# A change to a kernel

A Trainium2 kernel in raw Bass. Each change is traced through the code before it is run; then its result is given, and at the end why.

## The inputs

From the reference program:

~~~python
kernel_name = 'mk_vit_tower_d1_tok_img4096_r4_8986f3'
~~~

The reference program's inputs, by name, type and shape:

~~~text
x: float32 [32, 128, 64, 2]
L0_tok_log_dt: float32 [128]
L0_tok_B: float32 [128, 64, 2]
L0_tok_inv_A_real: float32 [128, 64]
L0_tok_A_imag: float32 [128, 64]
L0_attn_Win: float32 [128, 1024]
L0_attn_bin: float32 [128]
L0_attn_ln1_w: float32 [4, 128]
L0_attn_ln1_b: float32 [4, 128]
L0_attn_phz_re: float32 [4, 128]
L0_attn_phz_im: float32 [4, 128]
L0_attn_lc_re: float32 [4, 128]
L0_attn_lc_im: float32 [4, 128]
L0_attn_sc_lin: float32 [4, 128]
L0_attn_ln2_w: float32 [4, 128]
L0_attn_ln2_b: float32 [4, 128]
L0_attn_W1: float32 [4, 512, 128]
L0_attn_b1: float32 [4, 512]
L0_attn_W2: float32 [4, 128, 512]
L0_attn_b2: float32 [4, 128]
L0_attn_lnl_w: float32 [128]
L0_attn_lnl_b: float32 [128]
L0_attn_Wout: float32 [1024, 128]
L0_attn_bout: float32 [1024]
L0_ffn_W_base: float32 [1024, 1024]
L0_ffn_b_base: float32 [1024]
L0_ffn_W_router: float32 [8, 1024]
L0_ffn_A: float32 [8, 16, 1024]
L0_ffn_B: float32 [8, 1024, 16]
~~~

## The kernel

This version passes the check below. Parts that the changes do not touch are left out, as marked.

~~~python
from contextlib import ExitStack
import concourse.bass as bass
from concourse import mybir
F32 = mybir.dt.float32
F32R = mybir.dt.float32r
U32 = mybir.dt.uint32
I32 = mybir.dt.int32
ALU = mybir.AluOpType
ACT = mybir.ActivationFunctionType
AX_X = mybir.AxisListType.X
P = 128
C, L = 32, 1024
H = 128
D = 128
NL = 4
FC = 4
A = L // P
GH = 8
NG = H // GH
PAIR = 2
NP = GH // PAIR
CH = 4
NCH = C // CH
T = CH * H
E, RK = 8, 16
ER = E * RK
AR = ER + E
# ... lines 28 to 37 left out
NPOW = 7
# ... lines 39 to 41 left out
def wait(eng, semaphore, value):
    if isinstance(value, int) and value <= 0:
        return
    eng.wait_ge(semaphore, value)
def plain(eng, ready):
    eng.nop(nofuse=True)
def steps(eng, body, n, unroll=2):
    for k in range(unroll):
        body(k, k % unroll)
    with eng.Fori(unroll, n - unroll, unroll) as i:
        for k in range(unroll):
            body(i + k, k)
    for k in range(n - unroll, n):
        body(k, k % unroll)
def tower_slots(eng, slot):
    def at(lay, t, lo, hi):
        def run(offset):
            if not lo <= t - offset < hi:
                return None
            return lay * NCH + (t - offset), (t - offset) % NCH, lay + (t - offset) // NCH
        slot(run)
    for t in range(NCH):
        at(0, t, 0, NCH)
    with eng.Fori(1, NL) as lay:
        for t in range(NCH):
            at(lay, t, -NCH, NCH)
    for t in range(NCH, NCH + 4):
        at(NL - 1, t, -NCH, NCH)
def build_program(nc, x1, x2, params, vecs_in, bin_in, win_t, w1_t, w2_t, wout_t, wbase_t, bbase_in,
                  ar_t, lora_b, k_spill, out):
    with ExitStack() as ctx:
        def sem(name):
            return ctx.enter_context(nc.semaphore(name))
        def held(stack, name, shape, dt=F32):
# ... lines 76 to 82 stand in the diff
        cos_s = held(ctx, "cos_s", [P, NL, H])
        sin_s = held(ctx, "sin_s", [P, NL, H])
        last_t = held(ctx, "last_t", [P, NL, D])
        vecs = held(ctx, "vecs", [P, NVEC])
        cols = held(ctx, "cols", [P, 20, NL])
        stat6 = held(ctx, "stat6", [P, 2, 2, CH, 6])
        mv = held(ctx, "mv", [P, 2, 2, CH, 2])
        vare = held(ctx, "vare", [P, 2, 2, CH])
        rstd = held(ctx, "rstd", [P, 2, 2, CH])
        powers = held(ctx, "powers", [P, 3, NL])
# ... lines 93 to 98 stand in the diff
        s1 = held(front, "s1", [P, H, A])
        s2 = held(front, "s2", [P, H, A])
        decay_pow = held(front, "decay_pow", [P, NPOW, H])
        turns = held(front, "turns", [P, H])
        iota_b = held(front, "iota_b", [P, H])
        x1b = held(front, "x1b", [P, 2, GH, C])
        x2b = held(front, "x2b", [P, 2, GH, C])
        angle = held(front, "angle", [P, GH, P])
        whole = held(front, "whole", [P, GH, P])
        decay = held(front, "decay", [P, GH, P])
# ... lines 109 to 127 stand in the diff
        act_s = held(tower, "act_s", [P, 2, CH, H])
# ... lines 129 to 135 left out
        w1c = held(tower, "w1c", [P, FC * P])
# ... lines 137 to 149 stand in the diff
        lg = held(ctx, "lg", [P, 2, E])
# ... lines 151 to 154 left out
        gated = held(ctx, "gated", [P, 2, ER])
        gh = held(ctx, "gh", [P, 2, H], F32R)
        gl = held(ctx, "gl", [P, 2, H], F32R)
# ... lines 158 to 161 left out
        mvf = held(ctx, "mvf", [P, 2, 2])
# ... lines 163 to 169 stand in the diff
        s_m1, s_m2, s_kp, s_ke = sem("s_m1"), sem("s_m2"), sem("s_kp"), sem("s_ke")
# ... lines 171 to 177 stand in the diff
            sem(n) for n in (
# ... lines 179 to 194 stand in the diff
        def big(i):
            return kt[:, 8 + i].rearrange("p a h -> p (a h)").rearrange("p (h a) -> p h a", a=A)
# ... lines 197 to 212 stand in the diff
                sp.dma_start(x2b[:, u], x2[:, bass.ds(q * GH, GH), :]).then_inc(s_x[u], 16)
            steps(sp, load_x, NG)
            sp.wait_ge(s_ke, H // PAIR)
            with sp.Fori(0, C) as c:
                sp.dma_start(k_spill[bass.ds(c, 1)].rearrange("o p a h -> p (o a) h"),
# ... lines 218 to 237 stand in the diff
            load_k(0, 0)
            def store(c, u):
                if not (isinstance(c, int) and c == C - 1):
                    load_k(c + 1, 1 - u)
                sp.wait_ge(o_out, c + 1)
                sp.dma_start(out[bass.ds(c * H, H), :], h1[:, u, :]).then_inc(o_st, 16)
            steps(sp, store, C)
            sp.wait_ge(o_st, 16 * C)
        @block.gpsimd
        def _(pool):
            g = nc.gpsimd
            g.memset(over_l[:], 1.0 / L)
            g.memset(ones[:], 1.0)
            for i, e in enumerate((-0.5, 0.5, -1.0)):
                g.memset(powers[:, i, :], e)
            g.memset(decay[:, :, 0:1], 1.0)
            g.iota(iota_b[:], [[1, H]], base=0, channel_multiplier=0, allow_small_or_imprecise_dtypes=True)
            g.iota(iota8[:], [[1, E]], base=0, channel_multiplier=0, allow_small_or_imprecise_dtypes=True)
            g.memset(ident[:], 0.0).then_inc(s_const, 1)
            pool.wait_ge(s_const, 1)
            g.affine_select(out=ident[:], in_=ident[:], compare_op=ALU.not_equal, fill=1.0, base=0,
                            pattern=[[-1, P]], channel_multiplier=1).then_inc(s_ident, 1)
            def make_decay(q, u):
                wait(pool, s_vand, q)
                for k in range(NPOW):
                    n = 1 << k
                    if k:
                        pool.wait_ge(s_decay, q * NPOW + k)
                    plain(pool, s_const)
                    g.tensor_tensor(decay[:, :, n:2 * n], decay[:, :, 0:n],
                                    decay_pow[:, k, bass.ds(q * GH, GH)].unsqueeze(2).broadcast_to([P, GH, n]),
                                    ALU.mult).then_inc(s_decay, 1)
            def make_m1(q, u):
                pool.wait_ge(s_x[u], (q - u) * 16 + 32)
                for p in range(NP):
                    wait(pool, s_kp, q * NP + p - 1)
                    plain(pool, s_const)
                    g.tensor_tensor(
                        m1[:, p % 2],
                        x1b[:, u, PAIR * p:PAIR * (p + 1), :].unsqueeze(2).broadcast_to([P, PAIR, A, C]),
                        s1[:, bass.ds(q * GH + PAIR * p, PAIR), :].unsqueeze(3).broadcast_to([P, PAIR, A, C]),
                        ALU.mult).then_inc(s_m1, 1)
            pool.wait_ge(s_setd, 3)
# ... lines 281 to 289 stand in the diff
                done[0] += 1
                ins.then_inc(s_pool, 1)
# ... lines 292 to 306 left out
            tt(ci, v(ZIM), inv, ALU.mult).then_inc(s_tab, 1)
            pool.wait_ge(s_tab, 1)
            pool.wait_ge(s_tanh, 1)
            rp = vand[:, 0, 0:NL, :]
            b1_, b2_, b3_, b4_ = vand[:, 0, NL:GH, :], vand[:, 1, 0:NL, :], vand[:, 1, NL:GH, :], decay[:, 0:NL, :]
            pool.wait_ge(s_kp, H // PAIR)
            g.memset(cos_t[:, :, 0:1], 1.0)
            g.memset(rp[:, :, 0:1], 1.0)
            step(g.memset(sin_t[:, :, 0:1], 0.0))
            step(g.tensor_copy(pc, cr))
# ... lines 317 to 349 left out
            step(tt(b1_, b1_, rp, ALU.mult))
# ... lines 351 to 357 stand in the diff
            pool.wait_ge(s_res, NCH)
            pool.wait_ge(s_spill, 16 * C)
            pool.wait_ge(s_last, 1)
# ... lines 361 to 371 left out
            def slot(run):
                if s0 := run(0):
                    k, n, lay = s0
                    rstd_of(k, 0, n % 2, s_mv1, s_ve1, s_rs1)
                if s1_ := run(1):
                    k, n, lay = s1_
                    pool.wait_ge(s_s, k + 1)
                    wait(pool, s_ss, k - 1)
                    plain(pool, s_const)
                    tt(us[:, n % 2], act_s[:, n % 2], sin_t[:, bass.ds(lay, 1), :].broadcast_to([P, CH, H]),
                       ALU.mult).then_inc(s_us, 1)
                if s2_ := run(2):
                    k, n, lay = s2_
                    rstd_of(k, 1, n % 2, s_mv2, s_ve2, s_rs2)
                if s0:
                    k, n, lay = s0
                    pool.wait_ge(s_xn1, k + 1)
                    plain(pool, s_const)
                    r = res[:, n * CH:(n + 1) * CH, :]
                    tt(r, r, last_t[:, bass.ds(lay, 1), :].broadcast_to([P, CH, D]), ALU.add).then_inc(s_hl, 1)
                if s1_:
                    k, n, lay = s1_
                    sc = scan_c[:, n % 2]
                    pool.wait_ge(s_sc, k + 1)
                    plain(pool, s_const)
                    tt(sc, sc, cos_s[:, bass.ds(lay, 1), :].broadcast_to([P, CH, H]), ALU.mult).then_inc(s_m1t, 1)
# ... lines 398 to 404 stand in the diff
                g.tensor_scalar(rsf[:, u, 0:1], mvf[:, u, 1:2], EPS, None, ALU.add).then_inc(f_ve, 1)
                pool.wait_ge(f_ve, c + 1)
                tt(rsf[:, u, 1:2], rsf[:, u, 0:1], powers[:, 0, 0:1], ALU.pow).then_inc(f_rs, 1)
            def front_bias(c, u):
# ... lines 409 to 415 stand in the diff
                more = not (isinstance(c, int) and c == C - 1)
# ... lines 417 to 425 left out
                tt(h1[:, u], h1[:, u], bbase[:], ALU.add).then_inc(o_hb, 1)
            steps(pool, last, C)
        @block.scalar
        def _(act):
            a = nc.scalar.activation
            act.wait_ge(s_setd, 1)
            a(sh, turns[:], ACT.Sin, scale=TWO_PI / 2)
            a(sn, turns[:], ACT.Sin, scale=TWO_PI).then_inc(s_seta, 1)
# ... lines 434 to 441 stand in the diff
            def evacuate(q, u):
                for p in range(NP):
                    act.wait_ge(s_kp, q * NP + p + 1)
# ... lines 445 to 450 stand in the diff
                if not (isinstance(q, int) and q == NG - 1):
# ... lines 452 to 463 stand in the diff
                act.wait_ge(s_proj, j + 1)
                wait(act, s_projt, j - 1)
                a(m1[:, u].rearrange("p h a c -> p (h a c)"), psum[:, u, :], ACT.Copy).then_inc(s_projb, 1)
            steps(act, project, NCH)
            act.wait_ge(s_lastp, 1)
            a(last_t[:].rearrange("p l d -> p (l d)"), psum[:, 6, :], ACT.Copy).then_inc(s_last, 1)
            act.wait_ge(s_spill, 16 * C)
            act.wait_ge(s_res, NCH)
            def vec(i):
                return vecs[:, bass.ds(i, 1)]
            def slot(run):
                if s3 := run(3):
                    k, n, lay = s3
                    wait(act, s_w2, k - 1)
# ... lines 478 to 496 left out
                if s2_ := run(2):
                    k, n, lay = s2_
                    act.wait_ge(s_tc, k + 1)
                    wait(act, s_w1, (k - 1) * FC)
# ... lines 501 to 528 stand in the diff
                more = not (isinstance(c, int) and c == C - 1)
                act.wait_ge(o_px, c + 1)
                wait(act, o_st, 16 * (c - 1))
                nc.scalar.copy(h1[:, u].rearrange("p (b n) -> p b n", b=2), psum[:, 2:4, :]).then_inc(o_h1, 1)
                if more:
                    front_z(c + 1, 1 - u)
# ... lines 535 to 544 stand in the diff
            v = nc.vector
# ... lines 546 to 634 left out
            dve.wait_ge(s_vecs, 16)
# ... lines 636 to 641 stand in the diff
                    ins = ts(angle[:, k, :], iota_b[:], turns[:, bass.ds(q * GH + k, 1)],
# ... lines 643 to 647 left out
                tt(angle[:], angle[:], whole[:], ALU.subtract).then_inc(s_angle, 1)
            def make_vand(q, u):
                dve.wait_ge(s_sin, q + 1)
# ... lines 651 to 659 stand in the diff
                       s2[:, bass.ds(q * GH + PAIR * p, PAIR), :].unsqueeze(3).broadcast_to([P, PAIR, A, C]),
                       ALU.mult).then_inc(s_m2, 1)
            dve.wait_ge(s_setd, 4)
            make_angles(0, 0)
            make_vand(0, 0)
            def group(q, u):
                more = not (isinstance(q, int) and q == NG - 1)
# ... lines 667 to 687 stand in the diff
                dve.wait_ge(s_stat, (j + 1) * CH)
                st = psum[:, 4 + u, 0:2 * CH]
                mean = mv[:, 0, u, :, 0]
# ... lines 691 to 727 left out
            def slot(run):
# ... lines 729 to 759 left out
                if s1_:
# ... lines 761 to 766 left out
                    tt(scan_s[:, n % 2], scan_s[:, n % 2], sin_s[:, bass.ds(lay, 1), :].broadcast_to([P, CH, H]),
# ... lines 768 to 789 stand in the diff
                plain(dve, s_const)
                v.bn_aggr(mvf[:, u], bsf[:, u]).then_inc(f_mv, 1)
            def front_norm(c, u):
                dve.wait_ge(f_rs, c + 1)
# ... lines 794 to 817 stand in the diff
                more = not (isinstance(c, int) and c == C - 1)
# ... lines 819 to 836 left out
                tt(gate[:, u, 2:3], top[:, u, 1:2], top[:, u, 0:1], ALU.subtract).then_inc(o_gd, 1)
# ... lines 838 to 845 stand in the diff
                v.reciprocal(gate[:, u, 5:6], gate[:, u, 4:5]).then_inc(o_rt, 1)
# ... lines 847 to 852 left out
                tt(wsel[:, u, 0], wsel[:, u, 0], wsel[:, u, 1], ALU.add).then_inc(o_wt, 1)
# ... lines 854 to 865 stand in the diff
# ... lines 866 to 868 left out
        def _(pe):
            mm = nc.tensor.matmul
# ... lines 871 to 878 stand in the diff
                    pe.wait_ge(s_m1, q * NP + p + 1)
                    pe.wait_ge(s_m2, q * NP + p + 1)
                    wait(pe, s_ke, (q - 1) * NP + p + 1)
                    for h in range(PAIR):
                        o = psum[:, p, h * A * C:(h + 1) * A * C]
                        w = vand[:, u, p * PAIR + h, :]
                        mm(o, w, m1[:, p % 2, h].rearrange("p a c -> p (a c)"), start=True, stop=False)
# ... lines 886 to 892 stand in the diff
# ... lines 893 to 897 left out
# ... lines 898 to 904 stand in the diff
                pe.wait_ge(s_projb, j + 1)
                for c in range(CH):
                    y = m1[:, u].rearrange("p h a c -> p (h a c)")[:, c * H:(c + 1) * H]
                    ins = nc.tensor.transpose(psum[:, 2 + u, c * D:(c + 1) * D], y, ident[:])
                ins.then_inc(s_projt, 1)
            steps(pe, project, NCH)
            pe.wait_ge(s_tab, 2)
            for k in range(NL):
                ins = nc.tensor.transpose(psum[:, 6, k * D:(k + 1) * D], vand[:, 0, NL + k, :], ident[:])
            ins.then_inc(s_lastp, 1)
            pe.wait_ge(s_res, NCH)
            pe.wait_ge(s_last, 1)
            def transposes(bank, src):
# ... lines 918 to 920 left out
            def slot(run):
# ... lines 922 to 946 left out
                if s3:
# ... lines 948 to 952 left out
                    ins.then_inc(s_w2, 1)
                if s2_:
                    k, n, lay = s2_
                    pe.wait_ge(s_xn2, k + 1)
# ... lines 957 to 989 stand in the diff
                for k in chunks:
                    for b in range(2):
                        cols_b = slice(b * 512, (b + 1) * 512)
                        mm(psum[:, 5 + b, :], xh[:, u, k, :], wbh[:, k, cols_b], start=(k == 0), stop=False)
                        mm(psum[:, 5 + b, :], xh[:, u, k, :], wbl[:, k, cols_b], start=False, stop=False)
# ... lines 995 to 1023 stand in the diff
                    mm(psum[:, 5 + b, :], gh[:, u], lbh[:, cols_b], start=False, stop=False)
                    mm(psum[:, 5 + b, :], gh[:, u], lbl[:, cols_b], start=False, stop=False)
                    ins = mm(psum[:, 5 + b, :], gl[:, u], lbh[:, cols_b], start=False, stop=True)
                ins.then_inc(o_fin, 1)
            steps(pe, last, C)
def kernel(x, L0_tok_log_dt, L0_tok_B, L0_tok_inv_A_real, L0_tok_A_imag, L0_attn_Win, L0_attn_bin, L0_attn_ln1_w,
# ... lines 1030 to 1046 left out
    quarter = np.repeat(np.array([0.25, 0.0], np.float32), P // 2)[:, None]
# ... lines 1048 to 1081 left out
~~~

## The check

Each version is built for the chip and then run in the instruction-level simulator with its race detector on. The run must end, and the outputs must be finite and agree with the reference within bounds. A version can fail by a data race, a semaphore race, a deadlock, NaN or inf, wrong values, a read of memory that it has not written, or a refusal by the build. The simulator fills memory that was never written with NaN and refuses most reads of bytes that still belong to an earlier tile. The race detector takes semaphore waits and drains, with what follows from them, as order. Queue order serves between TensorE's matmuls and transposes, except in the row-tile case below; on another engine it does not order a compute instruction's write after an earlier compute instruction's read, whatever the distance. It also counts as data races, when nothing orders them, two engines on one PSUM bank and 32-partition quadrant, reads included; two matmuls from different row tiles of one tiling mode into one bank and quadrant; and two Pool instructions in which different Q7 cores both read or both write the same 16 partitions, the cores being counted from each operand's start partition. A wait on an engine's compute instruction covers its earlier compute instructions. Most reads of SBUF or PSUM bytes last written under another tensor's name are refused, padding included.

## Change 1, to the kernel above

~~~diff
--- before.py
+++ after.py
@@ -76,7 +76,6 @@
             return stack.enter_context(nc.sbuf_tensor(name, shape, dt))
         res = held(ctx, "res", [P, C, D])
         ident = held(ctx, "ident", [P, P])
-        ident_r = held(ctx, "ident_r", [P, P], F32R)
         over_l = held(ctx, "over_l", [P, P])
         cos_t = held(ctx, "cos_t", [P, NL, H])
         sin_t = held(ctx, "sin_t", [P, NL, H])
@@ -93,6 +92,8 @@
         iota8 = held(ctx, "iota8", [P, E])
         warm = held(ctx, "warm", [P, 1])
         ones = held(ctx, "ones", [P, 1])
+        wmean = held(ctx, "wmean", [P, L])
+        armean = held(ctx, "armean", [P, AR])
         psum = ctx.enter_context(nc.psum_tensor("psum", [P, 8, 512], F32))
         front = ExitStack()
         kt = held(front, "kt", [P, C, A, H])
@@ -109,19 +110,16 @@
         vand = held(front, "vand", [P, 2, GH, P])
         m1 = held(front, "m1", [P, 2, PAIR, A, C])
         m2 = held(front, "m2", [P, 2, PAIR, A, C])
-        winc = held(front, "winc", [P, A, D])
         binb = held(front, "binb", [P, D])
         front.close()
         wbh = held(ctx, "wbh", [P, A, L], F32R)
         wbl = held(ctx, "wbl", [P, A, L], F32R)
         arc = held(ctx, "arc", [P, A, AR])
-        arh = held(ctx, "arh", [P, A, AR], F32R)
-        arl = held(ctx, "arl", [P, A, AR], F32R)
         lbh = held(ctx, "lbh", [P, L], F32R)
         lbl = held(ctx, "lbl", [P, L], F32R)
-        woh = held(ctx, "woh", [P, L], F32R)
-        wol = held(ctx, "wol", [P, L], F32R)
+        wo = held(ctx, "wo", [P, L])
         bbase = held(ctx, "bbase", [P, L])
+        wraw = held(ctx, "wraw", [P, 2, L])
         tower = ExitStack()
         xn1 = held(tower, "xn1", [P, 2, CH, D])
         xn2 = held(tower, "xn2", [P, 2, CH, D])
@@ -137,13 +135,10 @@
         w2c = held(tower, "w2c", [P, FC, D])
         dec = held(tower, "dec", [P, NL, CH, H])
         tower.close()
-        wraw = held(ctx, "wraw", [P, 2, L])
         xnf = held(ctx, "xnf", [P, 2, D])
         zf = held(ctx, "zf", [P, 2, H])
-        zh = held(ctx, "zh", [P, 2, H], F32R)
-        zl = held(ctx, "zl", [P, 2, H], F32R)
         kb = held(ctx, "kb", [P, 2, A, H])
-        xf = held(ctx, "xf", [P, A, H])
+        xf = held(ctx, "xf", [P, 2, A, H])
         xh = held(ctx, "xh", [P, 2, A, H], F32R)
         xl = held(ctx, "xl", [P, 2, A, H], F32R)
         h1 = held(ctx, "h1", [P, 2, L])
@@ -163,7 +158,7 @@
         rsf = held(ctx, "rsf", [P, 2, 2])
         s_vecs, s_par, s_win, s_bin = (sem(n) for n in ("s_vecs", "s_par", "s_win", "s_bin"))
         s_x = [sem("s_x0"), sem("s_x1")]
-        s_const, s_ident, s_identr = sem("s_const"), sem("s_ident"), sem("s_identr")
+        s_const, s_ident = sem("s_const"), sem("s_ident")
         s_dve, s_pool = sem("s_dve"), sem("s_pool")
         s_setd, s_seta = sem("s_setd"), sem("s_seta")
         s_angle, s_sin, s_decay, s_vand = sem("s_angle"), sem("s_sin"), sem("s_decay"), sem("s_vand")
@@ -171,7 +166,7 @@
         s_wmean, s_winc = sem("s_wmean"), sem("s_winc")
         s_sq, s_red, s_stat, s_wvar, s_wr = sem("s_sq"), sem("s_red"), sem("s_stat"), sem("s_wvar"), sem("s_wr")
         s_proj, s_projb, s_projt, s_res = sem("s_proj"), sem("s_projb"), sem("s_projt"), sem("s_res")
-        s_dvew = sem("s_dvew")
+        s_dvew, s_half, s_sum = sem("s_dvew"), sem("s_half"), sem("s_sum")
         s_spill = sem("s_spill")
         (s_bn1, s_mv1, s_ve1, s_rs1, s_xn1, s_ta, s_s, s_us, s_uc, s_sc, s_ss, s_m1t, s_m2t, s_m, s_hl, s_tb,
          s_h1, s_bn2, s_mv2, s_ve2, s_rs2, s_xn2, s_tc, s_z, s_w1, s_hid, s_w2, s_y, s_td, s_h2, s_wl) = (
@@ -179,16 +174,15 @@
                 "bn1", "mv1", "ve1", "rs1", "xn1_ready", "ta", "s_ready", "us", "uc", "sc", "ss", "m1t", "m2t",
                 "m_ready", "hl", "tb", "h1_done", "bn2", "mv2", "ve2", "rs2", "xn2_ready", "tc", "z_ready", "w1_done",
                 "hid_ready", "w2_done", "y_ready", "td", "h2_done", "wl"))
-        (f_bn, f_mv, f_ve, f_rs, f_xn, f_tp, f_z, f_zh, f_zl, f_wo, f_kb, f_x, f_xh, f_xl) = (
-            sem("f_" + n) for n in ("bn", "mv", "ve", "rs", "xn", "tp", "z", "zh", "zl", "wo", "kb", "x",
-                                    "xh", "xl"))
+        (f_bn, f_mv, f_ve, f_rs, f_xn, f_tp, f_z, f_wo, f_kb, f_x, f_xh, f_xl) = (
+            sem("f_" + n) for n in ("bn", "mv", "ve", "rs", "xn", "tp", "z", "wo", "kb", "x", "xh", "xl"))
         (o_px, o_pa, o_h1, o_bn, o_mv, o_ve, o_rs, o_hb, o_rt, o_gd, o_e, o_g, o_gt, o_gh, o_gl, o_fin, o_out,
          o_st) = (sem("o_" + n) for n in ("px", "pa", "h1", "bn", "mv", "ve", "rs", "hb", "rt", "gd", "e", "g",
                                           "gt", "gh", "gl", "fin", "out", "st"))
         o_wt = sem("o_wt")
         p_raw, f_k = ([sem(n + "0"), sem(n + "1")] for n in ("p_raw", "f_k"))
-        p_arc, p_bb, p_dve, p_pe, p_hi, p_mean, p_cen = (
-            sem("p_" + n) for n in ("arc", "bb", "dve", "pe", "hi", "mean", "cen"))
+        p_early, p_mean, p_means, p_cen, p_hi, p_lo, p_arc, p_arcen, p_rest = (
+            sem("p_" + n) for n in ("early", "mean", "means", "cen", "hi", "lo", "arc", "arcen", "rest"))
         s_tanh, s_tab, s_lastp, s_last, s_dec = (sem(n) for n in ("s_tanh", "s_tab", "s_lastp", "s_last", "s_dec"))
         block = ctx.enter_context(nc.Block())
         par = kt[:, 0:NPAR, 0, :]
@@ -197,16 +191,23 @@
         def col(i):
             return kt[:, 16 + i // 8, i % 8, :]
         lam, psi, em1, sh, sn, t0, t1, t2, gr, gi, kk, fr = (col(i) for i in range(12))
-        ex, en, er, eq, es = (kt[:, 20 + i, 0:2, :] for i in range(5))
+        ex, en, er, eq, es = (kt[:, 18 + i, 0:2, :] for i in range(5))
         a_, dt_ = ex[:, 0], ex[:, 1]
         ea, va, vb, ca, sa = (big(i) for i in range(5))
         wr_, wi_ = big(5), big(6)
+        w_early = kt[:, 24:32].rearrange("p c a h -> p c (a h)")
+        ar_early = kt[:, 6:8].rearrange("p c a h -> p (c a h)")[:, 0:A * AR].rearrange("p (a n) -> p a n", a=A)
+        win_early = res[:, 0:A, :]
+        winc = s2[:].rearrange("p h a -> p (h a)").rearrange("p (a d) -> p a d", a=A)
         @block.sync
         def _(sp):
             sp.dma_start(par, params).then_inc(s_par, 16)
             sp.dma_start(vecs[:], vecs_in).then_inc(s_vecs, 16)
-            sp.dma_start(winc[:], win_t).then_inc(s_win, 16)
+            sp.dma_start(win_early, win_t).then_inc(s_win, 16)
             sp.dma_start(binb[:], bin_in).then_inc(s_bin, 16)
+            sp.dma_start(ar_early, ar_t).then_inc(p_early, 16)
+            for k in range(0, A, 4):
+                sp.dma_start(w_early[:, k:k + 4], wbase_t[:, k:k + 4, :]).then_inc(p_early, 16)
             def load_x(q, u):
                 wait(sp, s_kp, (q - 1) * NP)
                 sp.dma_start(x1b[:, u], x1[:, bass.ds(q * GH, GH), :]).then_inc(s_x[u], 16)
@@ -218,20 +219,20 @@
                              kt[:, bass.ds(c, 1)].rearrange("p o a h -> p (o a) h")).then_inc(s_spill, 16)
             sp.wait_ge(s_spill, 16 * C)
             sp.wait_ge(s_res, NCH)
-            with sp.Fori(0, NL) as lay:
-                sp.wait_ge(s_w2, lay * NCH)
+            def load_layer(lay):
+                wait(sp, s_w2, lay * NCH)
                 sp.dma_start(w1c[:], w1_t[bass.ds(lay, 1)].rearrange("o d f -> (o d) f")).then_inc(s_wl, 16)
                 sp.dma_start(w2c[:], w2_t[bass.ds(lay, 1)].rearrange("o f c d -> (o f) c d")).then_inc(s_wl, 16)
+            load_layer(0)
             sp.dma_start(arc[:], ar_t).then_inc(p_arc, 16)
-            sp.dma_start(bbase[:], bbase_in).then_inc(p_bb, 16)
+            sp.dma_start(bbase[:], bbase_in).then_inc(p_rest, 16)
+            sp.dma_start(wo[:], wout_t).then_inc(p_rest, 16)
+            for i in range(1 + A):
+                wait(sp, p_lo, i - 1)
+                sp.dma_start(wraw[:, i % 2, :], lora_b if i == 0 else wbase_t[:, i - 1, :]).then_inc(p_raw[i % 2], 16)
+            with sp.Fori(1, NL) as lay:
+                load_layer(lay)
             sp.wait_ge(s_h2, NL * NCH)
-            for i in range(2 + 2 * A):
-                if 2 <= i < 4 or i >= 4 + A:
-                    sp.wait_ge(p_dve, i - 1 if i < 4 else i - 1 - A)
-                elif i >= 4:
-                    sp.wait_ge(p_pe, i - 3)
-                src = lora_b if i == 0 else wout_t if i == 1 else wbase_t[:, (i - 2) % A, :]
-                sp.dma_start(wraw[:, i % 2, :], src).then_inc(p_raw[i % 2], 16)
             def load_k(c, u):
                 wait(sp, f_x, c - 1)
                 sp.dma_start(kb[:, u], k_spill[bass.ds(c, 1)].rearrange("o p a h -> (o p) a h")).then_inc(f_k[u], 16)
@@ -281,9 +282,9 @@
             make_decay(0, 0)
             pool.wait_ge(s_setd, 4)
             def group(q, u):
-                make_m1(q, u)
                 if not (isinstance(q, int) and q == NG - 1):
                     make_decay(q + 1, 1 - u)
+                make_m1(q, u)
             steps(pool, group, NG)
             done = [0]
             def step(ins):
@@ -351,7 +352,22 @@
             tt(b1_, b1_, row(v(SCL)), ALU.mult)
             tt(cos_s[:], cos_t[:], row(v(SCL)), ALU.mult)
             tt(sin_s[:], sin_t[:], row(v(SCL)), ALU.mult).then_inc(s_tab, 1)
+            pool.wait_ge(s_ke, H // PAIR)
+            pool.wait_ge(s_lastp, 1)
+            half = vand[:, 0, 0:NL, :]
+            quarter = vand[:, 1, 0:2, :]
             def win_rstd(j, u):
+                for c in range(CH):
+                    kc = kt[:, bass.ds(j * CH + c, 1)].rearrange("p o a h -> p (o a) h")
+                    i = (j * CH + c) * 2
+                    plain(pool, s_const)
+                    tt(half, kc[:, 0:A // 2, :], kc[:, A // 2:A, :], ALU.add).then_inc(s_half, 1)
+                    pool.wait_ge(s_half, i + 1)
+                    tt(quarter, half[:, 0:2], half[:, 2:4], ALU.add).then_inc(s_half, 1)
+                    pool.wait_ge(s_half, i + 2)
+                    wait(pool, s_stat, j * CH + c - 1)
+                    tt(m2[:, c % 2, 0].rearrange("p a c -> p (a c)")[:, 0:H], quarter[:, 0], quarter[:, 1],
+                       ALU.add).then_inc(s_sum, 1)
                 pool.wait_ge(s_wvar, j + 1)
                 g.tensor_tensor(rstd[:, 0, u], vare[:, 0, u], powers[:, 0, 0:CH], ALU.pow).then_inc(s_wr, 1)
             steps(pool, win_rstd, NCH)
@@ -398,7 +414,24 @@
                     pool.wait_ge(s_m1t, k + 1)
                     pool.wait_ge(s_m2t, k + 1)
                     tt(sc, sc, scan_s[:, n % 2], ALU.add).then_inc(s_m, 1)
-            tower_slots(pool, slot)
+            def centre(i):
+                k = i - 1
+                pool.wait_ge(p_raw[i % 2], 16 * (i // 2 + 1))
+                if i:
+                    tt(wraw[:, i % 2], wraw[:, i % 2], wmean[:], ALU.subtract).then_inc(p_cen, 1)
+                pool.wait_ge(p_hi, i + 1)
+                hi, lo = (wbh[:, k], wbl[:, k]) if i else (lbh[:], lbl[:])
+                tt(lo, wraw[:, i % 2], hi.bitcast(F32), ALU.subtract).then_inc(p_lo, 1)
+            def slot_and_centre(run):
+                slot(run)
+                s0 = run(0)
+                if s0 and isinstance(s0[2], int):
+                    centre(s0[1] + 1)
+            pool.wait_ge(p_means, 1)
+            pool.wait_ge(p_arc, 16)
+            tt(arc[:], arc[:], armean[:].unsqueeze(1).broadcast_to([P, A, AR]), ALU.subtract).then_inc(p_arcen, 1)
+            centre(0)
+            tower_slots(pool, slot_and_centre)
             def front_rstd(c, u):
                 pool.wait_ge(f_mv, c + 1)
                 plain(pool, s_const)
@@ -409,7 +442,8 @@
                 pool.wait_ge(f_k[u], (c - u) * 8 + 16)
                 tt(kb[:, u], kb[:, u], vecs[:, BOUT:BOUT + A].unsqueeze(2).broadcast_to([P, A, H]),
                    ALU.add).then_inc(f_kb, 1)
-            pool.wait_ge(p_bb, 16)
+            pool.wait_ge(p_rest, 32)
+            pool.wait_ge(s_h2, NL * NCH)
             front_rstd(0, 0)
             front_bias(0, 0)
             def last(c, u):
@@ -434,8 +468,6 @@
             act.wait_ge(s_setd, 2)
             a(ca, va, ACT.Sin, scale=TWO_PI)
             a(sa, vb, ACT.Sin, scale=TWO_PI).then_inc(s_seta, 1)
-            act.wait_ge(s_ident, 1)
-            nc.scalar.copy(ident_r[:], ident[:]).then_inc(s_identr, 1)
             def sines(q, u):
                 act.wait_ge(s_angle, q * 3 + 3)
                 a(whole[:], angle[:], ACT.Sin, scale=TWO_PI).then_inc(s_sin, 1)
@@ -445,6 +477,9 @@
                     plain(act, s_ident)
                     a(kt[:, :, :, bass.ds(q * GH + p * PAIR, PAIR)].rearrange("p c a h -> p h a c"),
                       psum[:, p, :].rearrange("p (h a c) -> p h a c", h=PAIR, a=A), ACT.Copy).then_inc(s_ke, 1)
+            act.wait_ge(p_mean, 1)
+            nc.scalar.copy(armean[:], psum[:, 6, 0:AR])
+            nc.scalar.copy(wmean[:].rearrange("p (b n) -> p b n", b=2), psum[:, 4:6, :]).then_inc(p_means, 1)
             act.wait_ge(s_setd, 4)
             sines(0, 0)
             def group(q, u):
@@ -452,12 +487,15 @@
                     sines(q + 1, 1 - u)
                 evacuate(q, u)
             steps(act, group, NG)
+            act.wait_ge(s_m2, H // PAIR)
+            act.wait_ge(s_winc, 1)
+            nc.scalar.copy(winc, win_early).then_inc(s_winc, 1)
             act.wait_ge(s_ke, H // PAIR)
             act.wait_ge(s_tab, 1)
             a(cols[:, 6], cols[:, 2], ACT.Tanh).then_inc(s_tanh, 1)
             def project(j, u):
                 for c in range(CH):
-                    wait(act, s_red, (j * CH + c) * 2 - 2)
+                    wait(act, s_red, j * CH + c - 1)
                     plain(act, s_ident)
                     a((angle if c % 2 == 0 else whole)[:], kt[:, bass.ds(j * CH + c, 1)].rearrange("p o a h -> p (o a) h"),
                       ACT.Square).then_inc(s_sq, 1)
@@ -501,28 +539,29 @@
                     plain(act, s_ident)
                     a(zb[:, n % 2], psum[:, 0, :], ACT.Identity, bias=vec(lay + LN2B),
                       scale=vec(lay + LN2W)).then_inc(s_z, 1)
-            tower_slots(act, slot)
+            def leading(i):
+                if i:
+                    act.wait_ge(p_cen, i)
+                else:
+                    act.wait_ge(p_raw[0], 16)
+                nc.scalar.copy(wbh[:, i - 1] if i else lbh[:], wraw[:, i % 2]).then_inc(p_hi, 1)
+            def slot_and_leading(run):
+                slot(run)
+                s0 = run(0)
+                if s0 and isinstance(s0[2], int):
+                    leading(s0[1] + 1)
+            leading(0)
+            tower_slots(act, slot_and_leading)
             act.wait_ge(s_h2, NL * NCH)
-            for i, dst in enumerate((lbh, woh)):
-                act.wait_ge(p_raw[i], 16)
-                nc.scalar.copy(dst[:], wraw[:, i % 2, :]).then_inc(p_hi, 1)
-            act.wait_ge(p_cen, 1)
-            nc.scalar.copy(arh[:], arc[:]).then_inc(p_hi, 1)
-            for k in range(A):
-                act.wait_ge(p_cen, k + 2)
-                nc.scalar.copy(wbh[:, k, :], wraw[:, k % 2, :]).then_inc(p_hi, 1)
             def front_z(c, u):
                 act.wait_ge(f_tp, c + 1)
-                wait(act, f_zl, c - 1)
+                wait(act, f_wo, c - 1)
                 a(zf[:, u], psum[:, 7, 0:H], ACT.Identity, bias=vecs[:, LNLB:LNLB + 1],
                   scale=vecs[:, LNLW:LNLW + 1]).then_inc(f_z, 1)
-                act.wait_ge(f_z, c + 1)
-                wait(act, f_wo, c - 1)
-                nc.scalar.copy(zh[:, u], zf[:, u]).then_inc(f_zh, 1)
             def front_xh(c, u):
                 act.wait_ge(f_x, c + 1)
                 wait(act, o_fin, c - 1)
-                nc.scalar.copy(xh[:, u], xf[:]).then_inc(f_xh, 1)
+                nc.scalar.copy(xh[:, u], xf[:, u]).then_inc(f_xh, 1)
             front_z(0, 0)
             front_xh(0, 0)
             def last(c, u):
@@ -535,10 +574,11 @@
                 act.wait_ge(o_gd, c + 1)
                 act.wait_ge(o_rs, c + 1)
                 a(gate[:, u, 3:4], gate[:, u, 2:3], ACT.Exp, scale=rso[:, u, 1:2]).then_inc(o_e, 1)
+                act.wait_ge(o_gt, c + 1)
+                wait(act, o_fin, c - 1)
+                nc.scalar.copy(gh[:, u], psum[:, 7, 0:H]).then_inc(o_gh, 1)
                 if more:
                     front_xh(c + 1, 1 - u)
-                act.wait_ge(o_gt, c + 1)
-                nc.scalar.copy(gh[:, u], psum[:, 7, 0:H]).then_inc(o_gh, 1)
             steps(act, last, C)
         @block.vector
         def _(dve):
@@ -636,6 +676,10 @@
             stt(s1[:], wr_, vecs[:, SIGN:SIGN + 1], ea, ALU.mult, ALU.mult)
             stt(s2[:], wi_, -1.0, ea, ALU.mult, ALU.mult).then_inc(s_setd, 1)
             dve.wait_ge(s_const, 1)
+            dve.wait_ge(s_win, 16)
+            dve.wait_ge(s_wmean, 1)
+            tt(win_early, win_early, psum[:, 7, 0:D].unsqueeze(1).broadcast_to([P, A, D]),
+               ALU.subtract).then_inc(s_winc, 1)
             def make_angles(q, u):
                 wait(dve, s_sin, q)
                 for k in range(GH):
@@ -651,9 +695,9 @@
                 dve.wait_ge(s_decay, (q + 1) * NPOW)
                 wait(dve, s_kp, (q - 1) * NP)
                 tt(vand[:, u], decay[:], whole[:], ALU.mult).then_inc(s_vand, 1)
-            def make_m2(q, u):
+            def make_m2(q, u, pairs):
                 dve.wait_ge(s_x[u], (q - u) * 16 + 32)
-                for p in range(NP):
+                for p in pairs:
                     wait(dve, s_kp, q * NP + p - 1)
                     tt(m2[:, p % 2],
                        x2b[:, u, PAIR * p:PAIR * (p + 1), :].unsqueeze(2).broadcast_to([P, PAIR, A, C]),
@@ -667,21 +711,18 @@
                 if more:
                     dve.wait_ge(s_vand, q + 1)
                     make_angles(q + 1, 1 - u)
-                make_m2(q, u)
+                make_m2(q, u, range(NP // 2))
                 if more:
                     make_vand(q + 1, 1 - u)
+                make_m2(q, u, range(NP // 2, NP))
             steps(dve, group, NG)
-            dve.wait_ge(s_win, 16)
-            dve.wait_ge(s_wmean, 1)
-            tt(winc[:], winc[:], psum[:, 7, 0:D].unsqueeze(1).broadcast_to([P, A, D]), ALU.subtract).then_inc(s_winc, 1)
             dve.wait_ge(s_bin, 16)
+            dve.wait_ge(s_winc, 2)
             dve.wait_ge(s_ke, H // PAIR)
             def project(j, u):
                 for c in range(CH):
                     wait(dve, s_stat, j * CH + c - 1)
                     sums = m2[:, c % 2].rearrange("p h a c -> p (h a c)")
-                    kc = kt[:, bass.ds(j * CH + c, 1)].rearrange("p o a h -> p h (o a)")
-                    v.tensor_reduce(sums[:, 0:H], kc, AX_X, ALU.add).then_inc(s_red, 1)
                     dve.wait_ge(s_sq, j * CH + c + 1)
                     v.tensor_reduce(sums[:, H:2 * H], (angle if c % 2 == 0 else whole)[:].rearrange("p a h -> p h a"),
                                     AX_X, ALU.add).then_inc(s_red, 1)
@@ -768,22 +809,6 @@
                        ALU.mult).then_inc(s_m2t, 1)
             tower_slots(dve, slot)
             dve.wait_ge(s_h2, NL * NCH)
-            for i, (hi, lo) in enumerate(((lbh, lbl), (woh, wol))):
-                dve.wait_ge(p_hi, i + 1)
-                tt(lo[:], wraw[:, i % 2, :], hi[:].bitcast(F32), ALU.subtract).then_inc(p_dve, 1)
-            dve.wait_ge(p_arc, 16)
-            dve.wait_ge(p_mean, 1)
-            tt(arc[:], arc[:], psum[:, 2, 0:AR].unsqueeze(1).broadcast_to([P, A, AR]), ALU.subtract).then_inc(p_cen, 1)
-            dve.wait_ge(p_hi, 3)
-            tt(arl[:], arc[:], arh[:].bitcast(F32), ALU.subtract)
-            dve.wait_ge(p_mean, 2)
-            for k in range(A):
-                dve.wait_ge(p_raw[k % 2], 16 * (2 + A // 2 + k // 2))
-                w = wraw[:, k % 2, :]
-                tt(w.rearrange("p (b n) -> p b n", b=2), w.rearrange("p (b n) -> p b n", b=2), psum[:, 0:2, :],
-                   ALU.subtract).then_inc(p_cen, 1)
-                dve.wait_ge(p_hi, 4 + k)
-                tt(wbl[:, k, :], w, wbh[:, k, :].bitcast(F32), ALU.subtract).then_inc(p_dve, 1)
             def front_stats(c, u):
                 v.bn_stats(bsf[:, u], res[:, bass.ds(c, 1), :].rearrange("p o d -> p (o d)")).then_inc(f_bn, 1)
                 dve.wait_ge(f_bn, c + 1)
@@ -794,24 +819,20 @@
                 wait(dve, f_tp, c - 1)
                 ts(xnf[:, u], res[:, bass.ds(c, 1), :].rearrange("p o d -> p (o d)"), mvf[:, u, 0:1],
                    rsf[:, u, 1:2], ALU.subtract, ALU.mult).then_inc(f_xn, 1)
-            def front_zl(c, u):
-                dve.wait_ge(f_zh, c + 1)
-                wait(dve, f_wo, c - 1)
-                tt(zl[:, u], zf[:, u], zh[:, u].bitcast(F32), ALU.subtract).then_inc(f_zl, 1)
             def front_x(c, u):
                 dve.wait_ge(f_wo, c + 1)
                 dve.wait_ge(f_kb, c + 1)
-                wait(dve, f_xh, c)
-                tt(xf[:].rearrange("p a h -> p (a h)").rearrange("p (b n) -> p b n", b=2), psum[:, 0:2, :],
+                wait(dve, f_xh, c - 1)
+                wait(dve, o_pa, c - 1)
+                tt(xf[:, u].rearrange("p a h -> p (a h)").rearrange("p (b n) -> p b n", b=2), psum[:, 0:2, :],
                    kb[:, u].rearrange("p a h -> p (a h)").rearrange("p (b n) -> p b n", b=2),
                    ALU.add).then_inc(f_x, 1)
             def front_xl(c, u):
                 dve.wait_ge(f_xh, c + 1)
                 wait(dve, o_fin, c - 1)
-                tt(xl[:, u], xf[:], xh[:, u].bitcast(F32), ALU.subtract).then_inc(f_xl, 1)
+                tt(xl[:, u], xf[:, u], xh[:, u].bitcast(F32), ALU.subtract).then_inc(f_xl, 1)
             front_stats(0, 0)
             front_norm(0, 0)
-            front_zl(0, 0)
             front_x(0, 0)
             front_xl(0, 0)
             def last(c, u):
@@ -838,8 +859,6 @@
                 v.max_index(topi[:, u], top[:, u], lg[:, u]).then_inc(o_rt, 1)
                 dve.wait_ge(o_rt, rt + 3)
                 v.tensor_copy(gate[:, u, 0:2], topi[:, u, 0:2]).then_inc(o_rt, 1)
-                if more:
-                    front_zl(c + 1, 1 - u)
                 dve.wait_ge(o_e, c + 1)
                 ts(gate[:, u, 4:5], gate[:, u, 3:4], 1.0 / SCALING, 1.0 / SCALING, ALU.mult, ALU.add).then_inc(o_rt, 1)
                 dve.wait_ge(o_rt, rt + 5)
@@ -854,12 +873,12 @@
                 dve.wait_ge(o_wt, c + 1)
                 tt(gated[:, u].rearrange("p (e r) -> p e r", e=E), psum[:, 4, 0:ER].rearrange("p (e r) -> p e r", e=E),
                    wsel[:, u, 0].unsqueeze(2).broadcast_to([P, E, RK]), ALU.mult).then_inc(o_g, 1)
+                dve.wait_ge(o_gh, c + 1)
+                wait(dve, o_fin, c - 1)
+                tt(gl[:, u], psum[:, 7, 0:H], gh[:, u].bitcast(F32), ALU.subtract).then_inc(o_gl, 1)
                 if more:
                     front_x(c + 1, 1 - u)
                     front_xl(c + 1, 1 - u)
-                dve.wait_ge(o_gh, c + 1)
-                wait(dve, o_fin, c - 1)
-                tt(gl[:, u], psum[:, 7, 0:H], gh[:, u].bitcast(F32), ALU.subtract).then_inc(o_gl, 1)
                 dve.wait_ge(o_fin, c + 1)
                 dve.wait_ge(o_hb, c + 1)
                 stt(h1[:, u].rearrange("p (b n) -> p b n", b=2), psum[:, 5:7, :], rso[:, u, 1:2],
@@ -871,8 +890,15 @@
             pe.wait_ge(s_win, 16)
             pe.wait_ge(s_const, 1)
             for k in range(A):
-                ins = mm(psum[:, 7, 0:D], over_l[:], winc[:, k, :], start=(k == 0), stop=(k == A - 1))
+                ins = mm(psum[:, 7, 0:D], over_l[:], win_early[:, k, :], start=(k == 0), stop=(k == A - 1))
             ins.then_inc(s_wmean, 1)
+            pe.wait_ge(p_early, 48)
+            for k in range(A):
+                mm(psum[:, 6, 0:AR], over_l[:], ar_early[:, k, :], start=(k == 0), stop=(k == A - 1))
+                for b in range(2):
+                    ins = mm(psum[:, 4 + b, :], over_l[:], w_early[:, k, b * 512:(b + 1) * 512], start=(k == 0),
+                             stop=(k == A - 1))
+            ins.then_inc(p_mean, 1)
             def group(q, u):
                 pe.wait_ge(s_vand, q + 1)
                 for p in range(NP):
@@ -886,7 +912,7 @@
                         ins = mm(o, w, m2[:, p % 2, h].rearrange("p a c -> p (a c)"), start=False, stop=True)
                     ins.then_inc(s_kp, 1)
             steps(pe, group, NG)
-            pe.wait_ge(s_winc, 1)
+            pe.wait_ge(s_winc, 2)
             pe.wait_ge(s_ident, 1)
             pe.wait_ge(s_ke, H // PAIR)
             def project(j, u):
@@ -898,7 +924,8 @@
                 wait(pe, s_res, j - 1)
                 for c in range(CH):
                     sums = m2[:, c % 2].rearrange("p h a c -> p (h a c)")
-                    pe.wait_ge(s_red, (j * CH + c + 1) * 2)
+                    pe.wait_ge(s_red, j * CH + c + 1)
+                    pe.wait_ge(s_sum, j * CH + c + 1)
                     mm(psum[:, 4 + u, c:c + 1], sums[:, 0:H], ones[:], start=True, stop=True)
                     mm(psum[:, 4 + u, CH + c:CH + c + 1], sums[:, H:2 * H], ones[:], start=True,
                        stop=True).then_inc(s_stat, 1)
@@ -957,33 +984,20 @@
                     pe.wait_ge(s_s, min(k + 3, NL * NCH) if isinstance(k, int) else k + 3)
                     transposes(0, xn2[:, n % 2]).then_inc(s_tc, 1)
             tower_slots(pe, slot)
-            pe.wait_ge(s_h2, NL * NCH)
-            pe.wait_ge(p_arc, 16)
-            for k in range(A):
-                ins = mm(psum[:, 2, 0:AR], over_l[:], arc[:, k, :], start=(k == 0), stop=(k == A - 1))
-            ins.then_inc(p_mean, 1)
-            for k in range(A):
-                pe.wait_ge(p_raw[k % 2], 16 * (2 + k // 2))
-                for b in range(2):
-                    ins = mm(psum[:, b, :], over_l[:], wraw[:, k % 2, b * 512:(b + 1) * 512], start=(k == 0),
-                             stop=(k == A - 1))
-                ins.then_inc(p_pe, 1)
-            nc.tensor.transpose(psum[:, 7, 0:P], ident[:], ident[:]).then_inc(p_mean, 1)
-            pe.wait_ge(p_dve, 2 + A)
             def front_transpose(c, u):
                 pe.wait_ge(f_xn, c + 1)
                 wait(pe, o_gl, c - 1)
                 nc.tensor.transpose(psum[:, 7, 0:H], xnf[:, u], ident[:]).then_inc(f_tp, 1)
             def front_wout(c, u):
-                pe.wait_ge(f_zh, c + 1)
-                pe.wait_ge(f_zl, c + 1)
+                pe.wait_ge(f_z, c + 1)
                 wait(pe, f_x, c)
                 for k in range(A):
-                    o = psum[:, k // 4, (k % 4) * H:(k % 4 + 1) * H]
-                    mm(o, woh[:, k * P:(k + 1) * P], zh[:, u], start=True, stop=False)
-                    mm(o, woh[:, k * P:(k + 1) * P], zl[:, u], start=False, stop=False)
-                    ins = mm(o, wol[:, k * P:(k + 1) * P], zh[:, u], start=False, stop=True)
+                    ins = mm(psum[:, k // 4, (k % 4) * H:(k % 4 + 1) * H], wo[:, k * P:(k + 1) * P], zf[:, u],
+                             start=True, stop=True)
                 ins.then_inc(f_wo, 1)
+            pe.wait_ge(p_rest, 32)
+            pe.wait_ge(p_arcen, 1)
+            pe.wait_ge(p_lo, 1 + A)
             front_transpose(0, 0)
             front_wout(0, 0)
             def base(u, chunks):
@@ -995,29 +1009,27 @@
                         mm(psum[:, 5 + b, :], xl[:, u, k, :], wbh[:, k, cols_b], start=False, stop=False)
             def last(c, u):
                 more = not (isinstance(c, int) and c == C - 1)
-                pe.wait_ge(f_xl, c + 1)
+                pe.wait_ge(f_x, c + 1)
                 wait(pe, o_h1, c)
                 for k in range(A):
-                    o = psum[:, 2 + k // 4, (k % 4) * P:(k % 4 + 1) * P]
-                    mm(o, xh[:, u, k, :], ident_r[:], start=True, stop=False)
-                    ins = mm(o, xl[:, u, k, :], ident_r[:], start=False, stop=True)
+                    ins = nc.tensor.transpose(psum[:, 2 + k // 4, (k % 4) * P:(k % 4 + 1) * P], xf[:, u, k, :],
+                                              ident[:])
                 ins.then_inc(o_px, 1)
                 wait(pe, o_g, c)
                 for k in range(A):
-                    mm(psum[:, 4, 0:AR], xh[:, u, k, :], arh[:, k, :], start=(k == 0), stop=False)
-                    mm(psum[:, 4, 0:AR], xh[:, u, k, :], arl[:, k, :], start=False, stop=False)
-                    ins = mm(psum[:, 4, 0:AR], xl[:, u, k, :], arh[:, k, :], start=False, stop=(k == A - 1))
+                    ins = mm(psum[:, 4, 0:AR], xf[:, u, k, :], arc[:, k, :], start=(k == 0), stop=(k == A - 1))
                 ins.then_inc(o_pa, 1)
                 if more:
                     front_transpose(c + 1, 1 - u)
                 wait(pe, o_out, c)
+                pe.wait_ge(f_xl, c + 1)
                 base(u, range(0, A // 2))
+                pe.wait_ge(o_g, c + 1)
+                pe.wait_ge(f_z, c + 2 if more else c + 1)
+                nc.tensor.transpose(psum[:, 7, 0:ER], gated[:, u], ident[:]).then_inc(o_gt, 1)
                 if more:
                     front_wout(c + 1, 1 - u)
                 base(u, range(A // 2, A))
-                pe.wait_ge(o_g, c + 1)
-                pe.wait_ge(f_z, c + 2 if more else c + 1)
-                nc.tensor.transpose(psum[:, 7, 0:ER], gated[:, u], ident[:]).then_inc(o_gt, 1)
                 pe.wait_ge(o_gl, c + 1)
                 for b in range(2):
                     cols_b = slice(b * 512, (b + 1) * 512)
~~~

### Trace

1. Hunks in order.
   - Allocation: `ident_r`, front `winc`, `arh`, `arl`, `woh`, `wol`, `zh` and `zl` go. `wmean`, `armean` and `wo` come. `wraw` moves below `tower`, and `xf` gets two slots.
   - Semaphores: `s_half`, `s_sum` and the new `p_*` names. `ex..es` move from kt 20..24 to 18..22. `w_early` is kt 24:32, `ar_early` kt 6:8, `win_early` res 0:8, and `winc` becomes a view of `s2`.
   - SP: early loads (`p_early` 48), and `wraw` loads during tower layer 0.
   - Pool: `make_decay` before `make_m1`, window sums through vand into m2 with `s_half`/`s_sum`, `centre` in the tower.
   - ACT: copies of PSUM banks 4 to 6, copy into `winc`, `leading`, `gh` earlier.
   - DVE: early centring of `win_early`, `make_m2` split, no key sum any more, old weight preparation removed, `gl` earlier.
   - PE: early means into banks 4, 5, 6 and 7, `s_winc` 2, `s_sum` wait, plain fp32 for `front_wout`, the `xf` transposes and the `arc` matmuls.

2. Space. The outer part and front were 32 bytes smaller before (+4096 +544 −512 −4096). Printed outer tensors: res 16384, ident and over_l 1024, five tables 10240, wmean 4096, armean 544, cols to ones 1048, together 33336 plus 4·NVEC. Front: kt 131072, s1/s2 8192, decay_pow 3584, turns/iota_b 1024, x1b/x2b 4096, angle/whole/decay 12288, vand 8192, m1/m2 8192, binb 512, together 177152. The sum is 210488 + 4·NVEC bytes against about 212992. NVEC is in a left-out line. The tower base drops from 99072 to 94464 bytes past the front base, so that part shrinks.

3. Do the early loads hit setup scratch? `big(0..6)` is kt 8..14, `col` kt 16..17, `ex..es` 18..22, and `w_early` starts at 24. `ar_early` takes 1088 of the 2048 elements of kt 6:8. `par` is kt 0:NPAR, and NPAR is not printed, so no finding rests on it. Readiness: one ar load and two w loads give 48, which PE awaits. Later overwriting of kt by `evacuate` sits after ACT's `act.wait_ge(p_mean, 1)`, which covers the PE reads.

4. PSUM in the early phase. PE fills bank 7 (`s_wmean`), then 6, 4 and 5 (`p_mean`). DVE reads 7 after `s_wmean`, while PE is in other banks. ACT reads 6 and 4:6 after `p_mean`. Bank 4+u is next written in PE `project`, after `pe.wait_ge(s_ke, H // PAIR)`, and ACT's `s_ke` increments follow its mean copies. No bank clash there.

5. `winc` over `s2`. Last reader of s2 is DVE `make_m2`: NG·NP = 16·4 = 64 increments, and ACT waits `s_m2` ≥ 64. ACT also waits `s_winc` 1 from DVE, then raises it to 2. PE and DVE wait for 2, so res is not overwritten before the copy. Both names belong to s2, so ownership matches.

6. Group loop, q=0. Pool `make_decay(1)` waits `s_vand` 1, given by `make_vand(0, 0)`. It completes without anything from group 0, then `make_m1(0)` runs. DVE does pairs 0 and 1, then `make_vand(1)`, which waits `s_decay` 14, `s_sin` 2 and `s_kp` 0, all reachable. Then pairs 2 and 3. For middle q, `make_vand(q+1)` waits `s_kp` q·4, meaning group q−1 finished, and its m1 and m2 were already issued. At q=15 the extra work is skipped. No cycle in this loop.

7. Window sums on Pool, hazards. Chunk 0: half write makes `s_half` 1, wait 1, quarter makes 2, wait 2, sum into m2[:,0,0] with `s_sum` 1. Chunk 1 rewrites half after the quarter op was awaited. Its wait for `s_half` 3 covers the sum op that read quarter. The m2 slot is reused after `s_stat` ≥ j·4+c−1, which is the chunk two back. The addressed 128 values equal PE's `sums[:, 0:H]`. DVE writes H:2H, disjoint. Counts with one `s_red` per chunk agree in ACT (`j * CH + c - 1`) and PE (`j * CH + c + 1`).

8. Can Pool reach the window sums? Before them stand `pool.wait_ge(s_ke, H // PAIR)` and `pool.wait_ge(s_lastp, 1)`. The first is met by ACT after the groups: 64 evacuations. For the second, the only printed increment is on PE:
   `ins = nc.tensor.transpose(psum[:, 6, ...], vand[:, 0, NL + k, :], ident[:])`, then `ins.then_inc(s_lastp, 1)`.
   That code comes after `steps(pe, project, NCH)` and `pe.wait_ge(s_tab, 2)` in PE's stream.

9. What does PE need inside `project`? For j=0, c=0 it now has `pe.wait_ge(s_red, 1)` and `pe.wait_ge(s_sum, 1)`. `s_red` 1 comes from DVE after ACT's square. `s_sum` is raised only by the third Pool op in `win_rstd`, which lies behind `pool.wait_ge(s_lastp, 1)`. So:
   - PE stands at `s_sum` ≥ 1, value 0, in project(0).
   - Pool stands at `s_lastp` ≥ 1, value 0, before `win_rstd(0, 0)`.
   - `s_lastp` needs all 8 projects done on PE. `s_sum` needs `s_lastp`.
   
   The peeled trip k=0 of `steps` runs this unconditionally, so every schedule meets it. Each engine's stream is its own and a wait halts it; the Trainium skill's big-picture page gives each engine its own program counter, synchronised only through semaphores. TensorE's queue pulls ahead weight loads only, so the transposes cannot overtake.

10. Did the old order have this loop? Formerly Pool went from `s_tab` 2 straight into `win_rstd`, waiting `s_wvar`, and the key sum came from DVE. No Pool op before `project` needed `s_lastp`. The wait is new, and likely protects rp and b2 against reuse as half and quarter. It is the cycle's second edge.

11. Remaining places, briefly. `centre(i)` waits `p_raw` and `p_hi`; `leading(i)` waits `p_cen` i; SP waits `p_lo` i−1. For i=0, 1, 8 the chain is load, centre, leading, low part, without a cycle, and nine loads fill layer 0's eight slots plus the one before. `arc` and `wraw` over kt are loaded after `s_spill` and `s_res`. In `last`, `gh` and `gl` precede `front_x(c+1)`. Gated transpose needs `f_z` c+2, served by ACT's `front_z(c+1)` ahead of it. None of this is reached.

12. Weighing. The cycle PE(`s_sum`) → Pool(`s_lastp`) → PE is certain on printed lines and lies in the front phase, ahead of tower and output. The unseen NPAR and NVEC are only possible faults. Forecast: the run stops with PE and Pool waiting on each other, and ACT, DVE and SP blocked behind them.

Verdict before the run: it deadlocks (chance of passing: 2 in 100).

### Result

The version deadlocked.

~~~text
DeadlockException: Deadlock detected!
simulate(): machine quiescent with 13 timeline(s) still parked — deadlock:
  Core 0: PL waits for PE, PE waits for PL.
  The program has branches, so an instruction said to be still to come may never run.
  Core 0: PL is stuck at I-809 (EventSemaphore, just before kernel.py:364): s_lastp (Sem212) is 0 and must be >= 1. PE I-5410 (Matmult, kernel.py:940) would add 1, but comes 169 instructions after I-5105, where PE is stuck.
  Core 0: PE is stuck at I-5105 (Matmult, kernel.py:929): s_sum (Sem133) is 0 and must be >= 1. PL I-814 (TensorTensor, kernel.py:369) would add 1, but comes 3 instructions after I-809, where PL is stuck; 23 more instructions would add to it.
  Core 0: DVE is stuck at I-3412 (EventSemaphore, just before kernel.py:727): s_stat (Sem124) is 0 and must be >= 1. PE I-5106 (Matmult, kernel.py:930) would add 1, but comes 1 instruction after I-5105, where PE is stuck; 23 more instructions would add to it.
  Core 0: ACT is stuck at I-1930 (EventSemaphore, just before kernel.py:500): s_red (Sem123) is 2 and must be >= 3. DVE I-3413 (TensorReduce, kernel.py:727) would add 1, but comes 1 instruction after I-3412, where DVE is stuck; 21 more instructions would add to it.
  Core 0: SP is stuck at I-123 (DMACopy, kernel.py:224): s_res (Sem130) is 0 and must be >= 8. DVE I-3429 (TensorScalarPtr, kernel.py:742) would add 1, but comes 12 instructions after I-3412, where DVE is stuck; 5 more instructions would add to it.
~~~

## Trying a fix

Step 9 found this fault, step 8 its Pool edge: PL lacks `s_lastp` 1, PE lacks `s_sum` 1. PL had passed `s_tab` 2 with `s_res` 0, so the tables need no `project`. The repair must raise `s_lastp` before `project`; moving its transposes there keeps the Pool wait intact.

~~~diff
--- before.py
+++ after.py
@@ -916,4 +916,8 @@
             pe.wait_ge(s_ident, 1)
             pe.wait_ge(s_ke, H // PAIR)
+            pe.wait_ge(s_tab, 2)
+            for k in range(NL):
+                ins = nc.tensor.transpose(psum[:, 6, k * D:(k + 1) * D], vand[:, 0, NL + k, :], ident[:])
+            ins.then_inc(s_lastp, 1)
             def project(j, u):
                 wait(pe, s_projb, j - 1)
@@ -936,8 +940,4 @@
                 ins.then_inc(s_projt, 1)
             steps(pe, project, NCH)
-            pe.wait_ge(s_tab, 2)
-            for k in range(NL):
-                ins = nc.tensor.transpose(psum[:, 6, k * D:(k + 1) * D], vand[:, 0, NL + k, :], ident[:])
-            ins.then_inc(s_lastp, 1)
             pe.wait_ge(s_res, NCH)
             pe.wait_ge(s_last, 1)
~~~

PE now waits only for the finished tables, raises `s_lastp`, and enters `project`; Pool can then supply `s_sum`. Bank 6 was last read by ACT before its `s_ke` increments, and the printed part of `project` uses banks 0 to 5, so the early result survives until ACT copies it. Counts and space stay the same. The remaining risk is a second fault in the tower weight preparation or the rewritten output loop, neither of which ran; their printed waits trace cleanly. Chance of passing: 83 in 100.

The patched version passed the check.

The run confirms that `s_lastp` can be raised before `project` and that the tower and output paths hold; the patched version was not run on a chip. The patch cures the fault. It gives up the overlap of project 0's first PE work with Pool's tables. "The repair must raise `s_lastp` before `project`" is too strong: by the code, a Pool wait on `s_tab` 2 in its place would also break the cycle, untested.

## Why change 1 failed

The rule is in the code: a wait whose increment depends on that wait never ends. Before the change DVE made the key sums and Pool went from the tables to `win_rstd` with no wait on PE's last transposes, so PE's order, projects first, closed no loop. The Trainium skill's big-picture page gives each engine its own stream, synchronised by semaphores, so a chip would hang as well (not run).

The trace in hindsight. The forecast was right. Steps 8 and 9 decided it, and they hold.

Step 10 says that the wait "protects rp and b2 against reuse". It is not needed for that: PE's transposes read `vand[:, 0, NL + k, :]`, rows 4 to 7 of slot 0, while `half` takes rows 0 to 3 and `quarter` lies in slot 1. The protection comes from Pool's own `s_pool` waits in `step`, which already cover its last uses of rp and b2.

Steps 2 and 3 left NVEC and NPAR open as unprinted. The kernel was built and simulated, so space is settled, and in the patched version the check found no fault in the early loads. Step 11's tower and output paths, not reached in the first run, ran to the end in the patched version. Its "`leading(i)` waits `p_cen` i" and its chain through `centre` do not fit i = 0: `leading(0)` waits for `p_raw[0]` ≥ 16, and `centre(0)` subtracts no mean and only makes the low part. No cycle comes of it.

To carry over. When a producer moves to another engine's stream, list each wait standing before its first increment and follow what that wait's increment depends on, through other engines too. If it depends on something that comes after the consumer's wait on the moved producer in the consumer's stream, the engines block each other.
